# Fourier mixing, normalisation and a modulated deformable 3x3 convolution over image groups

A Trainium2 kernel in raw Bass, and a series of changes to it. Each change is traced through the code, then its result is given.

Before the main loop, the kernel builds the spectral terms, the mixed image `x1` and a padded normalised copy in DRAM. The main loop then handles one pair of image rows per set. Each engine runs its own `step` from N = -3 to `SETS`, pipelined so that offsets are made for set N + 3, hat functions and the first product for N + 2, strips and the other products for N + 1, gathers for N and the convolution for N - 1. The tensor engine works through the PSUM buffers `pE`, `pV`, `pM` and `pR`; the scalar and vector engines empty them into areas of the SBUF tensor `big` such as `A`, `VS`, `XT` and `U`, from which the scalar engine fills the four-slot ring `HT`, and gpsimd cuts strips and multiplies hats. Counting semaphores with per-set targets order all of this. When an offset exceeds `REACH`, a general gather path runs afterwards.

## The inputs

The reference program's inputs, by name, type and shape:

~~~text
x: float32 [8, 32, 128, 128]
L0_conv_w_x_r: float32 [32, 32, 16]
L0_conv_w_x_i: float32 [32, 32, 16]
L0_conv_w_y_r: float32 [32, 32, 16]
L0_conv_w_y_i: float32 [32, 32, 16]
L0_conv_mix_w: float32 [32, 32]
L0_conv_mix_b: float32 [32]
L1_conv_w_om: float32 [27, 32, 3, 3]
L1_conv_b_om: float32 [27]
L1_conv_weight: float32 [32, 32, 3, 3]
L1_conv_bias: float32 [32]
~~~

## The kernel

This version passes the check below. Parts that the changes do not touch are left out, as marked.

~~~python
import itertools
import concourse.bass as bass
from concourse import mybir
from contextlib import ExitStack
fp32 = mybir.dt.float32
fp16 = mybir.dt.float16
i32 = mybir.dt.int32
u32 = mybir.dt.uint32
ALU = mybir.AluOpType
ACT = mybir.ActivationFunctionType
AX = mybir.AxisListType
C = 32
H = W = 128
IPG = 4
P = IPG * C
HW = H * W
MODES = 16
KS = 3
TAPS = KS * KS
REACH = 2
NSH = 2 * REACH + 1
TILE_R, TILE_C = 2, 4
WIN_R, WIN_C = TILE_R + 2 * REACH, TILE_C + KS - 1 + 2 * REACH
REG = WIN_R * WIN_C
HALF = P // 2
TOP, LEFT = 3, 4
PADR = TOP + H + TOP
PADC = LEFT + W + LEFT
NT = W // TILE_C
NTP = NT // 2
NPAIR = H // TILE_R
NSET = NPAIR + 1
PX = TILE_R * W
OMC = 3 * TAPS
OMG = IPG * C
SQ = NSH * NSH
BLK = 32
QUADS = P // BLK
ROWS = KS * TILE_R
PB = ROWS * IPG
ROUNDS = KS
RPX = PB * BLK
EPX = PB * NTP
SLOT = IPG * NTP
TAPC = KS * TILE_C * ROWS
VROW = NT * KS * TILE_C
PRE = ROWS // 2
HTP = NTP // 2
VGROUPS = [(0, 6), (6, 11), (11, 16)]
NG = len(VGROUPS)
PLACES = ((1, 0), (0, 0), (0, 1), (0, 2), (1, 2), (1, 1))
FILLS = ((0, 1, 4), (1, 4, 6), (1, 0, 1))
RING = 4
TCH = 4
TPC = NTP // TCH
BN_EPS = 1e-5
XCH = 512
NXC = HW // XCH
RPC = XCH // W
LOADS = 8
XHR = 8
def build(nc, g_count, x, wxr, wxi, wyr, wyi, mixt, mixb, womt, bom, wct, biasc,
          dft, inv, ident_d, perm, sel, cols, gtab, out):
    ctx = ExitStack()
    with ctx:
        def sb(name, shape, dt=fp32):
            return ctx.enter_context(nc.sbuf_tensor(name, shape, dt))
        def pb(name, shape, dt=fp32):
            return ctx.enter_context(nc.psum_tensor(name, shape, dt))
        def sem(name):
            return ctx.enter_context(nc.semaphore(name))
        x1_d = nc.dram_tensor("x1_scratch", (g_count * P, HW), fp32, kind="Internal").ap()
        xh_d = nc.dram_tensor("xh_scratch", (g_count * P, PADR * PADC), fp32, kind="Internal").ap()
        xt_d = nc.dram_tensor("xt_scratch", (g_count * IPG * HW, C), fp32, kind="Internal").ap()
        AW = SLOT * TAPC
        VW = ROWS * VROW
        UW = 2 * KS * PB * NSH
        OMW = IPG * TILE_R * PADC
        sizes = [AW, VW, NTP * P, KS * RPX, UW, RING * UW, OMW, NTP * P]
        big = sb("big", [P, max(2 * HW, sum(sizes))])
        areas = [big[:, sum(sizes[:i]):sum(sizes[:i + 1])] for i in range(len(sizes))]
        X = [big[:, g * HW:(g + 1) * HW] for g in range(g_count)]
        A = areas[0].rearrange("p (n k) -> p n k", n=SLOT)
        VS = areas[1].rearrange("p (m k x) -> p m k x", m=ROWS, k=KS)
        XT = areas[2]
        PT = areas[3].rearrange("p (s n) -> p s n", s=KS)
        U = areas[4]
        HT = areas[5].rearrange("p (f s n) -> p f s n", f=2 * KS, s=RING)
# ... lines 89 to 128 left out
        def take(rows, n, dt=fp32):
            t = big[0:rows, at[0]:at[0] + n]
            at[0] += n
            return t if dt == fp32 else t.bitcast(dt)
# ... lines 133 to 143 left out
        g_int = take(P, 2 * TAPS, i32)
        g_flo = take(P, 2 * TAPS)
        g_gt = take(P, 2 * TAPS)
        g_cor = take(P, 4 * TAPS)
        g_cw = take(P, 4 * TAPS)
        g_ok = take(P, 4 * TAPS)
        g_in = take(P, 4 * TAPS)
        g_coef = take(P, 4 * TAPS)
        g_fidx = take(P, 4 * TAPS)
        g_idx = take(P, 4 * TAPS, u32)
        g_val = take(P, 4 * TAPS * C)
        g_tmp = take(P, TAPS * C)
        g_acc = take(P, TAPS * C)
        g_vT = take(KS * C, KS * W)
        g_out = take(C, W)
        pE = pb("pE", [P, QUADS * 512])
        pD = [pE[:, i * 512:(i + 1) * 512] for i in range(2)]
        pH = [pE[:, i * 512:(i + 1) * 512] for i in range(2, 4)]
        pVV = pb("pVV", [P, 2 * 512])
        pV = [pVV[:, i * 512:(i + 1) * 512] for i in range(2)]
        pO = pVV[:, :].rearrange("p (r n) -> p r n", r=2)
        pM = pb("pM", [P, 512])
        pR = pb("pR", [P, 512])
        ident_ld = sem("ident_ld")
        const_ld = sem("const_ld")
        zeroed = sem("zeroed")
        blocks_ld = sem("blocks_ld")
        x_ld = [[sem(f"x_ld{g}_{i}") for i in range(LOADS)] for g in range(g_count)]
        stats_done = sem("stats_done")
        colsum_done = sem("colsum_done")
        aggr = sem("aggr")
        sd_done = sem("sd_done")
        dve_own = sem("dve_own")
        hat_done = sem("hat_done")
        hatT_done = sem("hatT_done")
        rt_done = sem("rt_done")
        dft_done = sem("dft_done")
        fs_done = sem("fs_done")
        box_done = sem("box_done")
        bx_done = sem("bx_done")
        boxT_done = sem("boxT_done")
        bt_done = sem("bt_done")
        inv_done = sem("inv_done")
        terms_done = sem("terms_done")
        mix_done = sem("mix_done")
        x1_rows = sem("x1_rows")
        x1_done = sem("x1_done")
# ... lines 191 to 235 left out
        OWN = 31
        NCONST = 9
        NBLOCK = 5 * IPG + KS
        N_XH = H // XHR
        SETS = g_count * NSET
        LOADROWS = H // LOADS
        LOADCH = NXC // LOADS
        def wait(eng, s, v):
            if not (isinstance(v, int) and v <= 0):
                eng.wait_ge(s, v)
        def of_parity(n, g, q, skipped):
            return (n - q) - 2 * sum(1 for k in range(2) if (k * NSET + skipped) % 2 == q and
                                     (k < g or (k == g and skipped == 0)))
        def steps(eng, step, unroll, apart=False):
            def peeled(first, end):
                for N in range(first, end):
                    step(N, N % RING, {k: 0 <= N + k < SETS for k in range(-1, 4)}, lambda n: divmod(n, NSET))
            def looped(first, end, g):
                loops = (end - first) // unroll
                with eng.Fori(0, loops) as j:
                    for u in range(unroll):
                        step(j * unroll + (first + u), (first + u) % RING, {k: True for k in range(-1, 4)},
                             lambda n, g=g: (g, n - g * NSET))
                return first + loops * unroll
            at = -3
            for g in range(g_count if apart else 1):
                peeled(at, g * NSET + (5 if apart else 2))
                at = looped(g * NSET + (5 if apart else 2), ((g + 1) * NSET if apart else SETS) - 3, g)
            peeled(at, SETS + 1)
        def evacuate(gi, h):
            t0, t1 = VGROUPS[gi]
            x0, x1 = (h * NTP + t0) * TILE_C, (h * NTP + t1) * TILE_C
            dst = VS.rearrange("p m k x -> p (m k) x")[:, :, x0:x1]
            return dst, pV[h][:, 0:(t1 - t0) * TAPC].rearrange("p (n x) -> p n x", n=ROWS * KS)
        def expanded(kx, h):
            src = pE[:, h * 1024:(h + 1) * 1024].rearrange("p (a n) -> p a n", a=2)[:, :, 0:EPX]
            dst = A.rearrange("p n (r a m) -> p r a n m", r=ROUNDS, a=QUADS)
            return dst[:, kx, 2 * h:2 * h + 2], src.rearrange("p a (m n) -> p a n m", n=SLOT)
        def tiles_of(q, h, half):
            x = LEFT - KS + (h * NTP + half * HTP) * TILE_C
            w = win[:, q, 0:WIN_R, x:x + WIN_C]
            return bass.AP(w.tensor, w.offset, [w.ap[0], [TILE_C, HTP], [PADC, WIN_R], [1, WIN_C]])
        block = ctx.enter_context(nc.Block())
        @block.sync
        def _(sp):
            def load_images(g):
                xg = x[g * IPG:(g + 1) * IPG].rearrange("b c h w -> (b c) (h w)")
                for i in range(LOADS):
                    lo, hi = i * LOADROWS * W, (i + 1) * LOADROWS * W
                    sp.dma_start(X[g][:, lo:hi], xg[:, lo:hi]).then_inc(x_ld[g][i], 16)
# ... lines 286 to 325 left out
            sp.wait_ge(x1_st, 16 * LOADS * g_count)
            for q in range(2):
                sp.wait_ge(xh_st[q], 16 * (N_XH // 2) * g_count)
            def load_window(n, q, place):
                g, local = place(n)
                wait(sp, strips_done, (n - 1) * 2)
                sp.nop(nofuse=True)
                sp.dma_start(win[:, q, 0:WIN_R, :].rearrange("p a b -> p (a b)"),
                             xh_d[g * P:(g + 1) * P, bass.ds(local * (TILE_R * PADC), WIN_R * PADC)]) \
                    .then_inc(win_ld[q], 16)
            def load_rows(n, place):
                g, local = place(n)
                src = local * (TILE_R * PADC)
                wait(sp, om_done, n)
                sp.nop(nofuse=True)
                for ky in range(KS):
                    rows = xh_d[g * P:(g + 1) * P, bass.ds(src + (TOP - 1 + ky) * PADC, TILE_R * PADC)]
                    sp.dma_start(wino[ky * C:(ky + 1) * C, :, :, :].rearrange("c b r x -> c b (r x)"),
                                 rows.rearrange("(b c) n -> c b n", b=IPG)).then_inc(wino_ld, 16)
            def halves_of(t, g, pair, i):
                return t[g * P:(g + 1) * P, bass.ds(pair * PX + i * W, W)].rearrange("(r p) n -> p r n", r=2)
            def step(N, s, on, place):
                q = s % 2
                if on[3]:
                    load_rows(N + 3, place)
                if on[1]:
                    load_window(N + 1, 1 - q, place)
                g, local = place(N)
                if on[0] and not (isinstance(local, int) and local == NPAIR):
                    wait(sp, conv_read, N - 1)
                    sp.nop(nofuse=True)
                    for i in range(TILE_R):
                        sp.dma_start(x1r[i * HALF:(i + 1) * HALF, q, :, :], halves_of(x1_d, g, local, i)) \
                            .then_inc(x1_ld[q], 16)
                g, local = place(N - 1)
                if on[-1] and not (isinstance(local, int) and local == 0):
                    sp.wait_ge(out_ready, N - 1 - g)
                    sp.nop(nofuse=True)
                    for i in range(TILE_R):
                        sp.dma_start(halves_of(out, g, local - 1, i), outs[i * HALF:(i + 1) * HALF, 1 - q, :, :]) \
                            .then_inc(out_st[1 - q], 16)
            steps(sp, step, 2, True)
            for q in range(2):
                sp.wait_ge(out_st[q], 16 * NPAIR * g_count)
            sp.wait_ge(flag_set, 1)
            far = sp.value_load(flag_i[0:1, 0:1], min_val=0, max_val=1)
            with sp.If(far > 0):
                sp.dma_start(g_tab, gtab).then_inc(g_const, 16)
                sp.dma_start(g_bom, bom.rearrange("m o -> o m").to_broadcast([P, OMC])).then_inc(g_const, 16)
                sp.dma_start(g_wom, womt.rearrange("k c m -> c k m")).then_inc(g_const, 16)
                sp.dma_start(g_wc, wct.rearrange("(j k) c o -> (k c) j o", j=KS)).then_inc(g_const, 16)
                for g in range(g_count):
                    xt_v = xt_d[g * IPG * HW:(g + 1) * IPG * HW, :].rearrange("(i y x) c -> x y i c", i=IPG, y=H)
                    with sp.Fori(0, H) as r:
                        sp.dma_start(g_row, xh_d[g * P:(g + 1) * P, bass.ds(r * PADC + (TOP * PADC + LEFT), W)]) \
                            .then_inc(g_row_ld, 16)
                        sp.wait_ge(g_row_copied, r + (g * H + 1))
                        sp.nop(nofuse=True)
                        sp.dma_start(xt_v[:, bass.ds(r, 1), :, :].rearrange("x y i c -> x (y i) c"),
                                     g_rowT.rearrange("p (i c) -> p i c", i=IPG)).then_inc(g_row_st, 16)
                        sp.wait_ge(g_row_st, (r + (g * H + 1)) * 16)
                        sp.nop(nofuse=True)
                sp.sem_inc(g_ready, 1)
                for i in range(images):
                    m = g_sem[i // IPG]
# ... lines 391 to 402 left out
        def _(pool):
# ... lines 404 to 407 left out
            ring = HT[:, :, :, :].rearrange("p f s n -> p f (s n)")
            def product(n, slot, kx):
                if kx == 0:
                    pool.wait_ge(hats_done, n + 1)
                wait(pool, pt_done, (n - 1) * KS + (kx + 1))
                pool.nop(nofuse=True)
                end = slot * PB + PB // 2
                parts = [(end - PB, end, 0)] if slot else [(RING * PB - PB // 2, RING * PB, 0), (0, end, PB // 2)]
                for first, last, at in parts:
                    m = last - first
                    hy = ring[:, kx, first * NSH:last * NSH].rearrange("p (m s o) -> p m s o", s=NSH, o=1)
                    hx = ring[:, KS + kx, first * NSH:last * NSH].rearrange("p (m o s) -> p m o s", s=NSH, o=1)
                    shape = [P, m, NSH, NSH]
                    made = nc.gpsimd.tensor_tensor(
                        prod[:, kx, at:at + m, 0:SQ].rearrange("p m (a b) -> p m a b", a=NSH),
                        hy.to_broadcast(shape), hx.to_broadcast(shape), ALU.mult)
                made.then_inc(prod_done, 1)
            def cut_tiles(n, q, half):
                if half == 0:
                    pool.wait_ge(win_ld[q], (n - q) * 8 + 16)
                wait(pool, t_done, (n - 1) * TCH + 2 * half + 2)
                pool.nop(nofuse=True)
                for h in range(2):
                    last = nc.gpsimd.tensor_copy(
                        strips[:, half * HTP:(half + 1) * HTP, h, 0:REG].rearrange("p t (r x) -> p t r x", r=WIN_R),
                        tiles_of(q, h, half))
                last.then_inc(strips_done, 1)
            pool.wait_ge(x1_st, 16 * LOADS * g_count)
            pool.wait_ge(xh_done, N_XH * g_count)
            nc.gpsimd.memset(strips[:, :, :, REG:HALF], 0.0)
            nc.gpsimd.memset(HT[:, :, RING - 1, :], 0.0)
            def step(N, s, on, place):
                if on[1]:
                    cut_tiles(N + 1, 1 - s % 2, 0)
                    product(N + 1, (s + 1) % RING, 1)
                    product(N + 1, (s + 1) % RING, 2)
                if on[2]:
                    pool.wait_ge(lin_done, N + 3)
                    pool.wait_ge(msk_done, N + 3)
                    pool.nop(nofuse=True)
                    hy = HT[:, 0:KS, (s + 2) % RING, :].rearrange("p f (m k) -> p f m k", k=NSH)
                    m = msk[:, s % 2, :].rearrange("p (f m o) -> p f m o", f=KS, o=1)
                    nc.gpsimd.tensor_tensor(hy, hy, m.to_broadcast([P, KS, PB, NSH]),
                                            ALU.mult).then_inc(hats_done, 1)
                    product(N + 2, (s + 2) % RING, 0)
                if on[1]:
                    cut_tiles(N + 1, 1 - s % 2, 1)
            steps(pool, step, RING)
            pool.wait_ge(flag_set, 1)
            far = pool.value_load(flag_i[0:1, 0:1], min_val=0, max_val=1)
            with pool.If(far > 0):
                pool.wait_ge(g_ready, 1)
                for i in range(images):
                    m = g_sem[i // IPG]
                    at0 = (i % IPG) * H
                    with pool.Fori(0, H) as y:
                        pool.wait_ge(m["idx"], y + (at0 + 1))
                        pool.nop(nofuse=True)
                        for k in range(4 * TAPS):
                            nc.gpsimd.indirect_dma_start(
                                out=g_val[:, k * C:(k + 1) * C], out_offset=None, in_=xt_d,
                                in_offset=bass.IndirectOffsetOnAxis(ap=g_idx[:, k:k + 1], axis=0)) \
                                .then_inc(g_gather[i][k // TAPS], 16)
                        pool.wait_ge(m["valT"], y + (at0 + 1))
                        pool.nop(nofuse=True)
        @block.scalar
        def _(act):
            act.wait_ge(const_ld, 16 * NCONST)
            def deviation(g, n):
                act.wait_ge(aggr, n * g_count + g + 1)
                nc.scalar.activation(col1[:, g, 5 * n:5 * n + 1], mv[:, g, 1:2], ACT.Sqrt,
                                     bias=cols_s[:, 3:4]).then_inc(sd_done, 1)
# ... lines 480 to 482 left out
            def normalize(g, j, q):
                nc.scalar.activation(
                    stg[:, q, :, LEFT:LEFT + W],
                    X[g][:, bass.ds(j * (2 * XHR * W) + q * XHR * W, XHR * W)]
                    .rearrange("p (a b) -> p a b", b=W),
                    ACT.Identity, bias=col1[:, g, 7:8], scale=col1[:, g, 6:7]).then_inc(xh_done, 1)
# ... lines 489 to 499 left out
                        normalize(g, j, q)
            act.wait_ge(x1_st, 16 * LOADS * g_count)
            act.wait_ge(blocks_ld, 16 * NBLOCK)
            def samples(n, gi):
                act.wait_ge(v_done, n * NG + (gi + 1))
                nc.scalar.activation(*evacuate(gi, 0), ACT.Copy).then_inc(v_act, 1)
            def table(n, kx):
                act.wait_ge(e_done, n * ROUNDS + (kx + 1))
                nc.scalar.activation(*expanded(kx, 0), ACT.Copy).then_inc(e_act, 1)
            def turned(n, k):
                act.wait_ge(t_done, n * TCH + (k + 1))
                nc.scalar.activation(XT[:, k * 512:(k + 1) * 512], pR[:, :], ACT.Copy).then_inc(xt_done, 1)
            def step(N, s, on, place):
                if on[0]:
                    table(N, 0)
                if on[2]:
                    act.wait_ge(sub_done, N + 3)
                    nc.scalar.activation(U, U, ACT.Abs).then_inc(abs_done, 1)
                    act.wait_ge(abs_done, N + 3)
                    wait(act, prod_done, N * KS)
                    nc.scalar.activation(HT[:, :, (s + 2) % RING, :],
                                         U.rearrange("p (f n) -> p f n", f=2 * KS), ACT.Relu,
                                         bias=cols_s[:, 1:2], scale=-1.0).then_inc(lin_done, 1)
                if on[0]:
                    table(N, 1)
                if on[3]:
                    act.wait_ge(om_done, N + 4)
                    nc.scalar.activation(
                        om_s[:, :].rearrange("p (i j t) -> p i j t", i=TILE_R, t=NT),
                        pM[:, 0:PX].rearrange("p (i t j) -> p i j t", i=TILE_R, t=NT),
                        ACT.Identity, bias=bom_s[:, 0:1]).then_inc(om_act, 1)
                if on[0]:
                    table(N, 2)
                    turned(N, 3)
                if on[3]:
                    act.wait_ge(omT_done, N + 4)
                    wait(act, hats_done, N + 2)
                    nc.scalar.activation(msk[:, 1 - s % 2, :], pM[:, 2 * KS * PB:3 * KS * PB],
                                         ACT.Sigmoid).then_inc(msk_done, 1)
                for k in range(TCH):
                    if on[0] and k < NG:
                        samples(N, k)
                    if on[1] and k < TCH - 1:
                        turned(N + 1, k)
            steps(act, step, RING)
            act.wait_ge(flag_set, 1)
            far = act.value_load(flag_i[0:1, 0:1], min_val=0, max_val=1)
            with act.If(far > 0):
                for i in range(images):
                    m = g_sem[i // IPG]
                    at0 = (i % IPG) * H
                    with act.Fori(0, H) as y:
                        act.wait_ge(m["own"], y * OWN + (at0 * OWN + 1))
                        nc.scalar.activation(g_mask, g_om[:, 2 * TAPS:OMC], ACT.Sigmoid).then_inc(m["act"], 1)
        @block.vector
        def _(dve):
            own = [0]
            def link(ins):
                own[0] += 1
                ins.then_inc(dve_own, 1)
                dve.wait_ge(dve_own, own[0])
# ... lines 561 to 589 left out
            for g in range(g_count):
                dve.wait_ge(hatT_done, g + 1)
                src = (pM, pR)[g]
                nc.vector.tensor_copy(rt[:, g, :, :].rearrange("p a b -> p (a b)"), src[:, 0:2 * P]) \
                    .then_inc(rt_done, 1)
# ... lines 595 to 603 left out
            for g in range(g_count):
                for d in range(2):
                    o = (g * 2 + d) * P
                    v = pV[0][0:C, o:o + P].rearrange("c (f r b) -> c b r f", f=MODES, r=2)
                    for b in range(IPG):
                        last = nc.vector.tensor_copy(bx[:, g, d, b, :].rearrange("c (r f) -> c r f", r=2),
# ... lines 610 to 612 left out
            nc.vector.tensor_copy(bt[:, 0:g_count, :, :].rearrange("p a b c -> p (a b c)"),
                                  pV[1][0:2 * MODES, 0:g_count * 2 * P]).then_inc(bt_done, 1)
            dve.wait_ge(inv_done, 1)
            for g in range(g_count):
                link(nc.vector.tensor_tensor(col1[:, g, 4:5], pR[:, g:g + 1], mixb_s[:, :], ALU.add))
                nc.vector.tensor_scalar(xx[:, g, 0, :], pM[:, g * 2 * H:g * 2 * H + H], col1[:, g, 4:5],
                                        None, ALU.add)
# ... lines 620 to 644 left out
            dve.wait_ge(xh_done, N_XH * g_count)
            def samples(n, gi):
                dve.wait_ge(v_done, n * NG + (gi + 1))
                nc.vector.tensor_copy(*evacuate(gi, 1)).then_inc(v_dve, 1)
            def table(n, kx):
                dve.wait_ge(e_done, n * ROUNDS + (kx + 1))
                nc.vector.tensor_copy(*expanded(kx, 1)).then_inc(e_dve, 1)
            def turn(n, kx):
                dve.wait_ge(prod_done, n * KS + (kx + 1))
                wait(dve, e_done, (n - 1) * ROUNDS + (kx + 1))
                nc.vector.transpose(PT[:, kx, :], prod[:, kx, :, :].rearrange("p m k -> p (m k)")) \
                    .then_inc(pt_done, 1)
            def output(n, q, place):
                g, local = place(n)
                first = isinstance(local, int) and local == 0
                last = isinstance(local, int) and local == NPAIR
# ... lines 661 to 670 left out
                else:
                    dve.wait_ge(out_ready, n - g)
                    dve.sem_inc(conv_read, 1)
            def step(N, s, on, place):
                if on[0]:
                    table(N, 0)
                if on[1]:
                    turn(N + 1, 0)
                if on[-1]:
                    output(N - 1, 1 - s % 2, place)
                if on[0]:
                    table(N, 1)
                if on[1]:
                    turn(N + 1, 1)
                if on[2]:
                    dve.wait_ge(abs_done, N + 3)
                    nc.vector.tensor_tensor(reach[:, :], U.rearrange("p (m k) -> p m k", k=NSH)[:, :, REACH],
                                            reach[:, :], ALU.max).then_inc(reach_done, 1)
                if on[0]:
                    table(N, 2)
                if on[1]:
                    turn(N + 1, 2)
                if on[0]:
                    samples(N, 0)
                if on[3]:
                    dve.wait_ge(msk_done, N + 4)
                    wait(dve, lin_done, N + 3)
                    wait(dve, reach_done, N + 3)
                    off = pM[:, 0:2 * KS * PB].rearrange("p (m o) -> p m o", o=1)
                    shape = [P, 2 * KS * PB, NSH]
                    grid = cols_s[:, 4:4 + NSH].rearrange("p (a k) -> p a k", a=1)
                    nc.vector.tensor_tensor(U.rearrange("p (m k) -> p m k", k=NSH), off.to_broadcast(shape),
                                            grid.to_broadcast(shape), ALU.subtract).then_inc(sub_done, 1)
                if on[0]:
                    for gi in range(1, NG):
                        samples(N, gi)
            steps(dve, step, 2, True)
            dve.wait_ge(reach_done, SETS)
            link(nc.vector.tensor_reduce(rmax[:, :], reach[:, :], AX.X, ALU.max))
            nc.vector.tensor_tensor(rmax[:, :], rmax[:, :], cols_s[:, 2:3], ALU.min).then_inc(reach_col, 1)
            dve.wait_ge(reach_row, 1)
            link(nc.vector.tensor_reduce(flag[:, 0:1], pM[0:1, 0:P], AX.X, ALU.max))
            link(nc.vector.tensor_scalar(flag[:, 1:2], flag[:, 0:1], float(REACH), None, ALU.is_gt))
            nc.vector.tensor_copy(flag_i[:, :], flag[:, 1:2]).then_inc(flag_set, 1)
            dve.wait_ge(flag_set, 1)
            far = dve.value_load(flag_i[0:1, 0:1], min_val=0, max_val=1)
            with dve.If(far > 0):
# ... lines 718 to 722 left out
                def v4(t):
                    return t.rearrange("p (a d k) -> p a d k", a=2, d=2)
                for i in range(images):
                    m = g_sem[i // IPG]
                    at0 = (i % IPG) * H
                    with dve.Fori(0, H) as y:
                        done = [0]
                        def chain(ins):
                            done[0] += 1
                            ins.then_inc(m["own"], 1)
                            dve.wait_ge(m["own"], y * OWN + (at0 * OWN + done[0]))
                        v = nc.vector
                        dve.wait_ge(m["om"], y + (at0 + 1))
                        chain(v.tensor_tensor(g_om, pR[:, 0:OMC], g_bom, ALU.add))
                        chain(v.tensor_tensor(g_pos, g_om[:, 0:2 * TAPS], g_tab[:, 0:2 * TAPS], ALU.add))
                        chain(v.tensor_scalar(g_pos[:, 0:TAPS], g_pos[:, 0:TAPS],
# ... lines 739 to 781 left out
                        dve.wait_ge(m["conv"], y + (at0 + 1))
                        v.scalar_tensor_tensor(out=g_out, in0=pV[0][0:C, 0:W], scalar=bias_s[0:C, 0:1], in1=g_x1,
                                               op0=ALU.add, op1=ALU.add).then_inc(m["out"], 1)
        @block.tensor
        def _(pe):
# ... lines 787 to 789 left out
                def add_rows(k, start, stop):
                    return mm(pD[g][:, :], ident[:, :], X[g][:, bass.ds(k * XCH, XCH)], start=start, stop=stop)
# ... lines 792 to 803 left out
            for g in range(g_count):
                pe.wait_ge(hat_done, 2 * g + 2)
                for d in range(2):
                    last = nc.tensor.transpose((pM, pR)[g][:, d * P:(d + 1) * P], hats[:, g, d, :], ident[:, :])
                last.then_inc(hatT_done, 1)
            for g in range(g_count):
# ... lines 810 to 816 left out
            for g in range(g_count):
                pe.wait_ge(fs_done, g + 1)
                for d in range(2):
                    for f in range(MODES):
                        o = ((g * 2 + d) * MODES + f) * 2 * IPG
                        dst = pV[0][0:C, o:o + 2 * IPG]
                        for part in range(2):
                            w = wsp[:, 2 * d + part, :].rearrange("c (o f) -> c o f", f=MODES)[:, :, f]
# ... lines 825 to 828 left out
            for g in range(g_count):
                for d in range(2):
                    for b in range(IPG):
                        o = (g * 2 + d) * P + b * C
                        last = nc.tensor.transpose(pV[1][0:2 * MODES, o:o + C], bx[:, g, d, b, :],
                                                   ident[0:C, 0:C])
            last.then_inc(boxT_done, 1)
            pe.wait_ge(bt_done, 1)
            for g in range(g_count):
                for d in range(2):
                    o = (g * 2 + d) * H
                    mm(pM[:, o:o + H], bt[:, g, d, :], inv_s[:, :], start=True, stop=True)
                last = mm(pR[:, g:g + 1], mwb[:, :], col1[:, g, 2:3], start=True, stop=True)
            last.then_inc(inv_done, 1)
            def mix(g, j, q):
                mm(pD[q][:, :], wm[:, g, :], X[g][:, bass.ds(j * (2 * XCH) + q * XCH, XCH)],
                   start=True, stop=True).then_inc(mix_done, 1)
# ... lines 846 to 856 left out
            def spread(n, kx):
# ... lines 858 to 860 left out
                for i2 in range(TILE_R):
                    for h, u in itertools.product(range(2), range(QUADS)):
                        part = slice(u * BLK, (u + 1) * BLK)
                        src = PT[part, kx, :].rearrange("p (m b t) -> p m b t", m=ROWS, b=IPG)
                        o = pE[h * HALF:(h + 1) * HALF, u * 512:u * 512 + EPX] \
                            .rearrange("p (m b t) -> p m b t", m=ROWS, b=IPG)
                        last = mm(o[:, i2::TILE_R], sel_s[part, i2 * KS + kx, :],
                                  src[:, i2::TILE_R, :, h * NTP:(h + 1) * NTP], start=True, stop=True)
                last.then_inc(e_done, 1)
            def gather(n, gi):
                t0, t1 = VGROUPS[gi]
                if gi == 0:
                    pe.wait_ge(e_act, n * ROUNDS + ROUNDS)
                    pe.wait_ge(e_dve, n * ROUNDS + ROUNDS)
                    wait(pe, conv_read, n)
                pe.wait_ge(xt_done, n * TCH + (t1 + TPC - 1) // TPC)
                wait(pe, v_act, n * NG + gi)
                wait(pe, v_dve, n * NG + gi)
                pe.nop(nofuse=True)
                for t in range(t0, t1):
                    for b, h in itertools.product(range(IPG), range(2)):
                        part = slice(h * HALF, h * HALF + REG)
                        o = pV[h][b * C:(b + 1) * C, 0:(t1 - t0) * TAPC] \
                            .rearrange("p (m k x) -> p k x m", m=ROWS, k=KS)
                        x = (t - t0) * TILE_C
# ... lines 886 to 888 left out
            def turn_rows(n, k):
                wait(pe, xt_done, n * TCH + k)
                pe.wait_ge(strips_done, n * 2 + (k // 2 + 1))
                for u in range(TPC):
                    last = nc.tensor.transpose(pR[:, u * P:(u + 1) * P],
                                               strips[:, k * TPC + u, :, :].rearrange("p h x -> p (h x)"),
                                               ident[:, :])
                last.then_inc(t_done, 1)
            def offsets(n):
                wait(pe, sub_done, n)
                pe.wait_ge(wino_ld, n * (16 * KS) + 16 * KS)
                for kx in range(KS):
                    x0 = LEFT - 1 + kx
                    for b in range(IPG):
                        last = mm(pM[b * C:(b + 1) * C, 0:PX], wom[:, kx, :], wino[0:KS * C, b, :, x0:x0 + W],
                                  start=(kx == 0), stop=(kx == KS - 1))
                last.then_inc(om_done, 1)
            def turn_offsets(n):
                pe.wait_ge(om_act, n + 1)
                o = pM[:, 0:3 * KS * PB].rearrange("p (f m b) -> p f m b", f=3 * KS, m=ROWS)
                place_of = perm_s[:, :].rearrange("p (f m b) -> p f m b", f=3 * KS, m=ROWS)
                for i, m0, m1 in FILLS:
                    last = mm(o[:, :, m0:m1], om_s[:, i * W:(i + 1) * W], place_of[:, :, m0:m1],
                              start=True, stop=True)
                last.then_inc(omT_done, 1)
            def convolve(n):
                pe.wait_ge(v_act, n * NG + NG)
                pe.wait_ge(v_dve, n * NG + NG)
                pe.nop(nofuse=True)
                rows = [[m for m in PLACES[:PRE] + PLACES[PRE:] if m[0] == i] for i in range(TILE_R)]
                for turn in range(KS):
                    for kx in range(KS):
                        for i, r, o in itertools.product(range(TILE_R), range(2), range(2)):
                            mine = [PLACES.index(p) for p in rows[i]]
                            ahead = [p for p in mine if p < PRE]
# ... lines 924 to 930 left out
                            to = (i * 2 + o) * C
                            last = mm(pV[r][to:to + C, c:c + W],
                                      wc[part, PLACES[at][1] * KS + kx, o * C:(o + 1) * C], VS[part, m, kx, :],
                                      start=(at == same[0] and kx == 0), stop=(at == same[-1] and kx == KS - 1))
                last.then_inc(conv_done, 1)
            def step(N, s, on, place):
                if on[0]:
                    spread(N, 0)
                if on[-1]:
                    convolve(N - 1)
                if on[0]:
                    spread(N, 1)
                if on[3]:
                    offsets(N + 3)
                if on[0]:
                    spread(N, 2)
                    turn_rows(N, 3)
                if on[3]:
                    turn_offsets(N + 3)
                for k in range(TCH):
                    if on[0] and k < NG:
                        gather(N, k)
                    if on[1] and k < TCH - 1:
                        turn_rows(N + 1, k)
# ... lines 955 to 960 left out
            with pe.If(far > 0):
# ... lines 962 to 966 left out
                for i in range(images):
                    m = g_sem[i // IPG]
                    at0 = (i % IPG) * H
                    with pe.Fori(0, H) as y:
                        pe.wait_ge(m["load"], (y + (at0 + 1)) * 32)
                        for t in range(TAPS):
                            ky, kx = divmod(t, KS)
                            x0 = LEFT - 1 + kx
                            last = mm(pR[:, 0:OMC], g_win[:, ky, x0:x0 + W], g_wom[:, t, :],
                                      start=(t == 0), stop=(t == TAPS - 1))
                        last.then_inc(m["om"], 1)
# ... lines 978 to 983 left out
                        for j in range(KS):
                            last = mm(pV[0][0:C, 0:W], g_wc[:, j, :], g_vT[:, j * W:(j + 1) * W],
                                      start=(j == 0), stop=(j == KS - 1))
                        last.then_inc(m["conv"], 1)
def constants():
# ... lines 989 to 1004 left out
    perm = np.zeros((IPG, BLK, 3, KS, ROWS, IPG), np.float32)
    for f, kx, m, b in itertools.product(range(3), range(KS), range(ROWS), range(IPG)):
        perm[b, f * TAPS + PLACES[m][1] * KS + kx, f, kx, m, b] = 1
    a["perm"] = perm.reshape(P, 3 * KS * PB)
    sel = np.zeros((QUADS, BLK, TILE_R, KS, HALF), np.float32)
    for u, sy, sx, i, kx in itertools.product(range(QUADS), range(NSH), range(NSH), range(TILE_R), range(KS)):
        sel[u, sy * NSH + sx, i, kx, (i + sy) * WIN_C + u + kx + sx] = 1
    a["sel"] = sel.reshape(P, TILE_R * KS, HALF)
# ... lines 1013 to 1017 left out
def kernel(x, L0_conv_w_x_r, L0_conv_w_x_i, L0_conv_w_y_r, L0_conv_w_y_i, L0_conv_mix_w, L0_conv_mix_b,
# ... lines 1019 to 1037 left out
    args = [nc.dram_tensor("in_" + k, arrays[k].shape, mybir.dt.from_np(arrays[k].dtype),
                           kind="ExternalInput").ap() for k in names]
    out = nc.dram_tensor("out", (n * C, HW), fp32, kind="ExternalOutput").ap()
# ... lines 1041 to 1044 left out
~~~

## The check

Each version is built for the chip and then run in the instruction-level simulator with its race detector on. The run must end, and the outputs must be finite and agree with the reference within bounds. A version can fail by a data race (a PSUM bank conflict among them), a semaphore race, a deadlock, NaN or inf, wrong values, a read of memory that it has not written, or a refusal by the build. The simulator fills memory that was never written with NaN and refuses most reads of bytes that still belong to an earlier tile.

## Change 1, to the kernel above

~~~diff
--- before.py
+++ after.py
@@ -691,7 +691,8 @@
                 if on[1]:
                     turn(N + 1, 2)
                 if on[0]:
-                    samples(N, 0)
+                    for gi in range(NG):
+                        samples(N, gi)
                 if on[3]:
                     dve.wait_ge(msk_done, N + 4)
                     wait(dve, lin_done, N + 3)
~~~

In the vector block's step, the change replaces the single samples(N, 0) ahead of the U subtraction with a loop that calls samples(N, gi) for every gi below NG. Two things are to be checked: whether v_dve rises by exactly NG per step, as the waits in gather and convolve assume, and whether every v_done value awaited ahead of the U subtraction can be reached without that step's sub_done.

`samples` in the vector block ends in `.then_inc(v_dve, 1)`. The step still closes with `for gi in range(1, NG):`, so with `NG` of 3 it makes 3 + 2 = 5 copies. `gather` waits for `n * NG + gi` and `convolve` for `n * NG + NG`, counts built on three, so `v_dve` gains two extra per step.

`samples(N, 2)` needs `gather(N, 2)`. Ahead of that gather, `offsets(N + 3)` waits for `sub_done` of N + 3, raised in step N - 1; this step's subtraction raises N + 4. That place closes no circle.

In step 0 the first three copies bring `v_dve` to 3, which admits `convolve(0)`. After the subtraction `samples(0, 1)` runs again: its `v_done` of 2 is already reached, and it rewrites columns 88 to 107 of `VS`. The matmuls read `VS[part, m, kx, :]`, all 128 columns, and a wait for 3 does not cover a fourth copy. Read and write of `big` are unordered, a data race. The surplus would also admit `gather(1, 1)` at 4 before `samples(1, 0)`, but `convolve(0)` stands earlier on the tensor queue.

Verdict: it fails with a data race.

Result: the version failed with a data race.

~~~text
RaceCondition: Single-core race (core 0)
READ(big) without proper synchronization with prior op WRITE(big) which is DVE instruction #525, but this READ is only synchronized with DVE instructions through #523.
Prior Instruction I-3868 : DVE TensorCopy wait:S[v_done]>=2 out=[dt.float32@big_set+4696:[[32768, 128], [128, 18], [1, 20]]] in=[dt.float32@pVV_set+512:[[1024, 128], [1, 360]]]  update:S[v_dve]++1
Current Instruction I-6745 :  PE Matmult out=[dt.float32@pVV_set:[[1024, 32], [1, 128]]] in=[dt.float32@big_set+6144:[[32768, 64], [1, 128]], dt.float32@wc_set:[[576, 64], [1, 32]]] start_tensor_calc=True stop_tensor_calc=False tile_size=(64, 32) tile_position=(0, 0) 
~~~

## Change 2, to the kernel above

~~~diff
--- before.py
+++ after.py
@@ -46,7 +46,7 @@
 VROW = NT * KS * TILE_C
 PRE = ROWS // 2
 HTP = NTP // 2
-VGROUPS = [(0, 6), (6, 11), (11, 16)]
+VGROUPS = [(0, 4), (4, 8), (8, 12), (12, 16)]
 NG = len(VGROUPS)
 PLACES = ((1, 0), (0, 0), (0, 1), (0, 2), (1, 2), (1, 1))
 FILLS = ((0, 1, 4), (1, 4, 6), (1, 0, 1))
~~~

The change divides the sixteen tiles of VGROUPS into four groups of four instead of three of six, five and five, so NG becomes 4. Two things are to be checked: whether each XT chunk is read by its last gather of step N before turned(N + 1, k) overwrites it, and whether the range(TCH) loops of the tensor and scalar blocks serve all NG groups without a circular wait.

With `TPC` of 4, chunk k of `XT` holds tiles 4k to 4k + 3, and group k now spans those same tiles. The `xt_done` waits in `gather` become 4n + 1 to 4n + 4. `turned(N + 1, k)` waits for the `t_done` raised by the last transpose of `turn_rows(N + 1, k)`, which the tensor queue issues after `gather(N, k)`; for k = 3 that is in the following step. The Trainium skill's page on TensorE states that matmuls complete in program order, so chunk k has been read before it is overwritten.

Four tiles take 4 × 72 = 288 of a bank's 512 columns. In `range(TCH)`, `k < NG` now admits k = 3, so `v_act` rises by 4; the vector block makes 1 + 3 copies, so `v_dve` rises by 4 too. Both loops alternate alike: `gather(N, k)` then `turn_rows(N + 1, k)`, `samples(N, k)` then `turned(N + 1, k)`. The vector subtraction between copies 0 and 1 waits for `msk_done` of N + 4, raised before the scalar loop begins. Above k = 0, `gather(N, k)` needs the copies of group k - 1. The new `gather(N, 3)` stands behind `turn_rows(N + 1, 2)`, whose second cut is queued behind `lin_done` of N + 3 and `turn(N + 1, 0)`, both raised ahead of the groups, so every wait points backwards.

Verdict: it passes the check.

Result: the version passed the check.

## Change 3, to the kernel above

~~~diff
--- before.py
+++ after.py
@@ -520,8 +520,6 @@
                     nc.scalar.activation(HT[:, :, (s + 2) % RING, :],
                                          U.rearrange("p (f n) -> p f n", f=2 * KS), ACT.Relu,
                                          bias=cols_s[:, 1:2], scale=-1.0).then_inc(lin_done, 1)
-                if on[0]:
-                    table(N, 1)
                 if on[3]:
                     act.wait_ge(om_done, N + 4)
                     nc.scalar.activation(
@@ -529,8 +527,14 @@
                         pM[:, 0:PX].rearrange("p (i t j) -> p i j t", i=TILE_R, t=NT),
                         ACT.Identity, bias=bom_s[:, 0:1]).then_inc(om_act, 1)
                 if on[0]:
+                    samples(N, 0)
                     table(N, 2)
-                    turned(N, 3)
+                if on[1]:
+                    turned(N + 1, 0)
+                if on[0]:
+                    samples(N, 1)
+                if on[1]:
+                    turned(N + 1, 1)
                 if on[3]:
                     act.wait_ge(omT_done, N + 4)
                     wait(act, hats_done, N + 2)
~~~

In the scalar block's step, the change removes table(N, 1) and turned(N, 3), and adds samples(N, 0), turned(N + 1, 0), samples(N, 1) and turned(N + 1, 1) ahead of the Sigmoid. Two things are to be checked: whether e_act rises by ROUNDS per step, as its waits in the tensor block assume, and whether the v_done value that samples(N, 0) awaits can be reached before table(N, 2) runs.

`table` alone raises `e_act` in the scalar block, and the step now calls it for kx 0 and 2: two per step, against `n * ROUNDS + ROUNDS` in `gather` with `ROUNDS` of 3. `samples(N, 0)` waits for `gather(N, 0)`, which waits for `e_act` of 3N + 3, while `table(N, 2)` stands behind `samples(N, 0)`. Both places are faults, but both lie under `on[0]`, first true at N = 0.

At N = -1 only `on[1]` and later flags hold. The step calls `turned(0, 0)`, `turned(0, 1)`, the Sigmoid, and then the unchanged `for k in range(TCH):` calls both again. `t_done` of 2 comes from `turn_rows(0, 1)`, which waited for `xt_done` of 1, so it proves the first `turned(0, 0)` finished. It proves nothing about the first `turned(0, 1)`, which started on that value.

The second `turned(0, 1)` waits for the same 2 and writes the same 512 columns of `XT` in `big`, so the two writes are unordered: a data race. A chip is harmed too, since the second `turned(0, 0)` copies `pR` after `turn_rows(0, 1)` refilled it.

Verdict: it fails with a data race.

Result: the version failed with a data race.

~~~text
RaceCondition: Single-core race (core 0)
WRITE(big) without proper synchronization with prior op WRITE(big) which is Activation instruction #47, but this WRITE is only synchronized with Activation instructions through #46.
Prior Instruction I-2471 : ACT Activation wait:S[t_done]>=2 out=[dt.float32@big_set+7424:[[32768, 128], [1, 512]]] in=[dt.float32@pR_set:[[512, 128], [1, 512]], 0, 1, 0] func=ActivationFunctionType.Copy  update:S[xt_done]++1
Current Instruction I-2478 : ACT Activation wait:S[t_done]>=2 out=[dt.float32@big_set+7424:[[32768, 128], [1, 512]]] in=[dt.float32@pR_set:[[512, 128], [1, 512]], 0, 1, 0] func=ActivationFunctionType.Copy  update:S[xt_done]++1
~~~
